# A change to a kernel

A Trainium2 kernel in raw Bass. Each change is traced through the code before it is run; then its result is given, and at the end why.

## The inputs

The reference program's inputs, by name, type and shape:

~~~text
x: float32 [2, 1024, 2048]
ctx_4096: float32 [2, 2048, 2048]
g_xattn: float32 [1]
g_ffn: float32 [1]
L0_xattn_x1_scale: float32 [1]
L0_xattn_x1_zp: float32 [1]
L0_xattn_x2_scale: float32 [1]
L0_xattn_x2_zp: float32 [1]
L0_ffn_U: float32 [2048, 512]
L0_ffn_S: float32 [512]
L0_ffn_V: float32 [2048, 512]
~~~

## The kernel

This version passes the check below.

~~~python
import concourse.bass as bass
from concourse import mybir
from contextlib import ExitStack
def gated_block_program(nc, x, ctx_in, g_xattn, g_ffn, s1, z1, s2, z2, U, S, V, out):
    f32, bf16, f16, i32 = mybir.dt.float32, mybir.dt.bfloat16, mybir.dt.float16, mybir.dt.int32
    ALU, ACT, AX = mybir.AluOpType, mybir.ActivationFunctionType, mybir.AxisListType
    P = 128
    NB, SEQ, D = x.shape
    RANK = V.shape[1]
    KT = D // P
    RT = RANK // P
    W = 512
    NQ = D // W
    TB = SEQ // P
    NT = NB * TB
    CK = 2
    CQ = KT // CK
    CB = NQ * CQ
    NST = 4
    EPS = 1e-5
    MAGIC = 1.5 * 2.0 ** 23
    XS = 2.0 ** 9
    WS = 2.0 ** 14
    HS = 2.0 ** -15
    x_rows = x.rearrange("b s d -> (b s) d")
    out_rows = out.rearrange("b s d -> (b s) d")
    ctx_k = ctx_in.rearrange("b (k p) n -> b p k n", p=P)
    V_k = V.rearrange("(k p) r -> p k r", p=P)
    U_o = U.rearrange("(o p) r -> p o r", p=P)
    es = ExitStack()
    with es:
        def sb(name, shape, dt):
            return es.enter_context(nc.sbuf_tensor(name, shape, dt))
        def sem(name):
            return es.enter_context(nc.semaphore(name))
        q2 = sb("q2", [P, NQ, KT, W], bf16)
        v_hl = sb("v_hl", [P, KT, 2, W], f16)
        u_hl = sb("u_hl", [P, NQ, RT, 2, W], f16)
        ring = sb("ring", [P, 3, D], f32)
        qT = sb("qT", [P, 2, KT, P], bf16)
        xT_hi = sb("xT_hi", [P, KT, P], f16)
        xT_lo = sb("xT_lo", [P, KT, P], f16)
        piece = sb("piece", [P, 3, W], f32)
        qn = sb("qn", [P, 2, W], bf16)
        stage = sb("stage", [P, NST, CK, W], f32)
        hT_hi = sb("hT_hi", [P, RT, P], f16)
        hT_lo = sb("hT_lo", [P, RT, P], f16)
        corr = sb("corr", [P, D], f32)
        ident_f = sb("ident_f", [P, P], f32)
        ident_b = sb("ident_b", [P, P], bf16)
        ones_f = sb("ones_f", [P, P], f32)
        ones_b = sb("ones_b", [P, P], bf16)
        par = sb("par", [P, 6], f32)
        s_col = sb("s_col", [P, RT], f32)
        const = sb("const", [P, 24], f32)
        st1 = sb("st1", [P, NQ, 6], f32)
        st2 = sb("st2", [P, 2, NQ, 6], f32)
        ln1 = sb("ln1", [P, 8], f32)
        ln2 = sb("ln2", [P, 2, 8], f32)
        r1p = sb("r1p", [P, 2, NQ], f32)
        bvec = sb("bvec", [P, 2, 2], f32)
        ssq = sb("ssq", [P, 8 + 2 * NQ], f32)
        wsc = sb("wsc", [P, 1 + NQ, 5], f32)
        us_scale = sb("us_scale", [P, NQ, RT], f32)
        cy = sb("cy", [P, NQ], f32)
        def bank(name):
            return es.enter_context(nc.psum_tensor(name, [P, W], f32))
        acc = [bank("acc0"), bank("acc1")]
        hP = bank("hP")
        yP = [bank("y0"), bank("y1")]
        T = [bank("t0"), bank("t1"), bank("t2")]
        v_raw = u_hl[:, :, :, :, :].rearrange("p n r a w -> p (n r) (a w)").bitcast(f32)
        s_all = xT_hi[:, 0:2 * RT, :].rearrange("p k w -> p (k w)").bitcast(f32)
        junk = qn[:, :, :].rearrange("p a w -> p (a w)")
        (C_R1, C_R2, C_C1, C_C2, C_MC1, C_MC2, C_F1, C_F2, C_A, C_AF1, C_AF2, C_AFF, C_TG1, C_TG2,
         C_T0, C_SMAX, C_SMIN, C_TV) = [const[:, i:i + 1] for i in range(18)]
        P_S1, P_Z1, P_S2, P_Z2, P_G1, P_G2 = [par[:, i:i + 1] for i in range(6)]
        par_in = sem("par_in")
        x_in = sem("x_in")
        stage_in = [sem(f"stage_in{i}") for i in range(NST)]
        v_in = sem("v_in")
        y_stored = sem("y_stored")
        setup_ready = sem("setup_ready")
        tanh_ready = sem("tanh_ready")
        const_step = sem("const_step")
        ctx_scaled = sem("ctx_scaled")
        ctx_round = sem("ctx_round")
        q2_ready = sem("q2_ready")
        colsum_done = sem("colsum_done")
        corr_ready = sem("corr_ready")
        ln1_step = sem("ln1_step")
        ln1_sqrt = sem("ln1_sqrt")
        ln1_agg = sem("ln1_agg")
        ln1_agg2 = sem("ln1_agg2")
        st2_ready = sem("st2_ready")
        ln2_step = sem("ln2_step")
        ln2_sqrt = sem("ln2_sqrt")
        q_relu = sem("q_relu")
        q_round = sem("q_round")
        q_ready = sem("q_ready")
        t_written = sem("t_written")
        t_read = sem("t_read")
        row_step = sem("row_step")
        xc_ready = sem("xc_ready")
        s1_done = sem("s1_done")
        x1_ready = sem("x1_ready")
        xs_ready = sem("xs_ready")
        t_hi = sem("t_hi")
        mm3_done = sem("mm3_done")
        h_evac = sem("h_evac")
        y_done = sem("y_done")
        y_ready = sem("y_ready")
        sq_done = sem("sq_done")
        norm_sum = sem("norm_sum")
        norm_step = sem("norm_step")
        norm_sqrt = sem("norm_sqrt")
        split_hi = sem("split_hi")
        split_lo = sem("split_lo")
        ut_done = sem("ut_done")
        def base(u):
            return 2 * NQ + (2 * NQ + 1) * u - (NQ if u == NT - 1 else 0)
        def x_piece(u, p):
            return base(u) + p
        def h_piece(u):
            return base(u) + NQ
        def q_piece(t, j):
            return NQ * t + j if t < 2 else base(t - 2) + NQ + 1 + j
        def s1_unit(t, n):
            b, m = t // TB, t % TB
            return NQ * TB * b + (2 * n + m if m < 2 else NQ * m + n)
        def stage_count(c):
            extra = (D // P // CK) // NST if c >= CB else 0
            return 16 * (c // NST + 1 + extra)
        NU = D // P // CK
        N_CONST = 19
        NORM_STEPS = 7
        def boundary_chunks(u):
            b, n = u // TB + 1, u % TB - (TB - 2)
            return list(range(CB * b + CQ * n, CB * b + CQ * (n + 1))) if b < NB and n >= 0 else []
        has_s1 = lambda u: u % TB not in (0, TB - 1)
        has_last = lambda u: u % TB != TB - 1
        def unit_bank(t, n):
            m = t % TB
            return (yP, acc)[n % 2][m] if m < 2 else acc[s1_unit(t, n) % 2]
        def colsum_bank(b, n):
            return acc[0] if b > 0 and n == 0 else hP
        xq = lambda t, n: ring[:, t % 3, n * W:(n + 1) * W]
        tiles_of = lambda b: (TB * b, TB * b + 1)
        block = es.enter_context(nc.Block())
        @block.gpsimd
        def _(pool):
            nc.gpsimd.memset(ident_f[:, :], 0.0)
            nc.gpsimd.memset(ident_b[:, :], 0.0)
            nc.gpsimd.memset(ones_f[:, :], 1.0)
            nc.gpsimd.memset(ones_b[:, :], 1.0).then_inc(setup_ready, 1)
            pool.wait_ge(setup_ready, 1)
            for m in (ident_f, ident_b):
                nc.gpsimd.affine_select(out=m[:, :], in_=m[:, :], compare_op=ALU.not_equal, fill=1.0,
                                        base=0, pattern=[[-1, P]], channel_multiplier=1)\
                    .then_inc(setup_ready, 1)
        @block.sync
        def _(sp):
            def load_x(t):
                if t >= 3:
                    sp.wait_ge(y_stored, 32 * (t - 2))
                if t >= 1:
                    sp.wait_ge(x_in, 16 * t)
                sp.dma_start(ring[:, t % 3, :], x_rows[t * P:(t + 1) * P, :]).then_inc(x_in, 16)
            def load_chunks(b, n, first=0, end=CQ):
                for i in range(first, end):
                    c = CB * b + CQ * n + i
                    if NST <= c < CB or c >= CB + NST:
                        sp.wait_ge(q2_ready, c - NST + 1)
                    elif c >= CB:
                        sp.wait_ge(ut_done, NQ * RT)
                    sp.dma_start(stage[:, c % NST, :, :],
                                 ctx_k[b, :, CK * i:CK * i + CK, n * W:(n + 1) * W])\
                        .then_inc(stage_in[c % NST], 16)
            load_x(0)
            for i, a in enumerate((s1, z1, s2, z2, g_xattn, g_ffn)):
                with nc.allow_non_contiguous_dma(reason="one scalar to all partitions"):
                    sp.dma_start(par[:, i:i + 1], a.rearrange("(o a) -> o a", o=1).to_broadcast([P, 1]))\
                        .then_inc(par_in, 16)
            with nc.allow_non_contiguous_dma(reason="512 scales"):
                sp.dma_start(s_col[:, :], S.rearrange("(r p) -> p r", p=P)).then_inc(par_in, 16)
            sp.dma_start(s_all, S.rearrange("(o a) -> o a", o=1).to_broadcast([P, RANK])).then_inc(par_in, 16)
            load_chunks(0, 0)
            load_x(1)
            load_chunks(0, 1)
            load_chunks(0, 2)
            for i in range(4):
                sp.dma_start(v_raw[:, 4 * i:4 * i + 4, :], V_k[:, 4 * i:4 * i + 4, :]).then_inc(v_in, 16)
            load_chunks(0, 3)
            load_x(2)
            for i in range(NU):
                if i < NST:
                    sp.wait_ge(q2_ready, CB - NST + i + 1)
                else:
                    sp.wait_ge(ut_done, RT * ((i - NST) // 2 + 1))
                sp.dma_start(stage[:, i % NST, :, :], U_o[:, CK * i:CK * i + CK, :])\
                    .then_inc(stage_in[i % NST], 16)
            for u in range(NT - 3):
                if u % TB == TB - 2:
                    load_chunks(u // TB + 1, 0)
                    load_chunks(u // TB + 1, 1, 0, NST)
                if u % TB == TB - 1:
                    load_chunks(u // TB + 1, 1, NST, CQ)
                    for n in range(2, NQ):
                        load_chunks(u // TB + 1, n)
                load_x(u + 3)
        @block.tensor
        def _(pe):
            def q_transpose(t, j):
                i = q_piece(t, j)
                pe.wait_ge(q_ready, NQ * t + j + 1)
                if i >= 3:
                    pe.wait_ge(t_read, i - 2)
                dst = T[i % 3][:, 0:W // 2].bitcast(bf16)
                for k in range(4):
                    mm = nc.tensor.transpose(dst[:, k * P:(k + 1) * P], qn[:, j % 2, k * P:(k + 1) * P], ident_b[:, :])
                mm.then_inc(t_written, 1)
            def f_transpose(i):
                pe.wait_ge(t_read, i - 2)
                for k in range(4):
                    mm = nc.tensor.transpose(T[i % 3][:, k * P:(k + 1) * P], piece[:, i % 3, k * P:(k + 1) * P],
                                             ident_f[:, :])
                mm.then_inc(t_written, 1)
            def x_transpose(u, p):
                pe.wait_ge(xs_ready, NQ * u + p + 1)
                f_transpose(x_piece(u, p))
            def colsum(b, n, k0=0, k1=KT):
                if k0 == 0 and b > 0 and n == 0:
                    pe.wait_ge(x1_ready, NQ * TB * b)
                if k0 == 0 and b > 0 and n == 1:
                    pe.wait_ge(h_evac, TB * b)
                if k0 == 0 and n > 0:
                    pe.wait_ge(corr_ready, NQ * b + n)
                for k in range(k0, k1):
                    if k % CK == 0:
                        pe.wait_ge(q2_ready, CB * b + CQ * n + k // CK + 1)
                    mm = nc.tensor.matmul(colsum_bank(b, n)[:, :], ones_b[:, :], q2[:, n, k, :],
                                          start=(k == 0), stop=(k == KT - 1))
                if k1 == KT:
                    mm.then_inc(colsum_done, 1)
            def s1_part(t, n, k0, k1):
                i, b, m = s1_unit(t, n), t // TB, t % TB
                if k0 == 0:
                    pe.wait_ge(t_read, q_piece(t, NQ - 1) + 1)
                    if m >= 2:
                        pe.wait_ge(x1_ready, i - 1)
                    elif n >= 2:
                        pe.wait_ge(x1_ready, s1_unit(t, n - 2) + 1)
                    elif b > 0 and n == 0:
                        pe.wait_ge(y_ready, NQ * TB * b)
                    elif b > 0:
                        pe.wait_ge(x1_ready, NQ * TB * b)
                        pe.wait_ge(corr_ready, NQ * b + 1)
                    if i == 8:
                        pe.wait_ge(split_lo, 2 * KT)
                for k in range(k0, k1):
                    mm = nc.tensor.matmul(unit_bank(t, n)[:, :], qT[:, t % 2, k, :], q2[:, n, k, :],
                                          start=(k == 0), stop=(k == KT - 1))
                if k1 == KT:
                    mm.then_inc(s1_done, 1)
            def mm3(u, k0=0, k1=KT):
                if k0 == 0:
                    pe.wait_ge(corr_ready, NQ * (u // TB + 1))
                    if u == 0:
                        pe.wait_ge(split_lo, KT)
                    else:
                        pe.wait_ge(h_evac, u)
                for k in range(k0, k1):
                    if k % 4 == 0:
                        pe.wait_ge(t_read, x_piece(u, k // 4) + 1)
                    nc.tensor.matmul(hP[:, :], xT_hi[:, k, :], v_hl[:, k, 0, :], start=(k == 0), stop=False)
                    nc.tensor.matmul(hP[:, :], xT_hi[:, k, :], v_hl[:, k, 1, :], start=False, stop=False)
                    mm = nc.tensor.matmul(hP[:, :], xT_lo[:, k, :], v_hl[:, k, 0, :], start=False, stop=(k == KT - 1))
                if k1 == KT:
                    mm.then_inc(mm3_done, 1)
            def mm4(u, n):
                i = NQ * u + n
                if n == 0:
                    pe.wait_ge(t_read, h_piece(u) + 1)
                if u % TB == 0 and n < 2:
                    pe.wait_ge(x1_ready, s1_unit(u + 1, 2) + 1)
                if u == 0:
                    pe.wait_ge(split_lo, KT + RT * NQ if n < 2 else KT + RT * (n + 1))
                if i >= 2:
                    pe.wait_ge(y_ready, i - 1)
                for r in range(RT):
                    nc.tensor.matmul(yP[i % 2][:, :], hT_hi[:, r, :], u_hl[:, n, r, 0, :], start=(r == 0), stop=False)
                    nc.tensor.matmul(yP[i % 2][:, :], hT_hi[:, r, :], u_hl[:, n, r, 1, :], start=False, stop=False)
                    mm = nc.tensor.matmul(yP[i % 2][:, :], hT_lo[:, r, :], u_hl[:, n, r, 0, :],
                                          start=False, stop=(r == RT - 1))
                mm.then_inc(y_done, 1)
            def pair(b):
                t0, t1 = tiles_of(b)
                if b == 0:
                    pe.wait_ge(setup_ready, 3)
                    for j in range(NQ):
                        q_transpose(t0, j)
                for n in range(NQ):
                    if b == 0 or n > 0:
                        colsum(b, n)
                    s1_part(t0, n, 0, KT)
                    if b == 0 and n == 0:
                        for j in range(NQ):
                            q_transpose(t1, j)
                    if n < NQ - 1:
                        s1_part(t1, n, 0, KT)
                    if b == 0 and n == 1:
                        pe.wait_ge(sq_done, 8)
                        nc.tensor.matmul(T[2][:, 0:8], ones_f[:, :], ssq[:, 0:8], start=True, stop=True)\
                            .then_inc(norm_sum, 1)
            def u_quarter(n):
                pe.wait_ge(sq_done, 8 + 2 * n + 2)
                if n == 0:
                    pe.wait_ge(x1_ready, s1_unit(0, NQ - 1) + 1)
                    pe.wait_ge(x1_ready, s1_unit(1, 2) + 1)
                else:
                    pe.wait_ge(norm_step, NORM_STEPS * n + 1)
                nc.tensor.matmul(acc[0][:, 0:2], ones_f[:, :], ssq[:, 8 + 2 * n:10 + 2 * n], start=True, stop=True)\
                    .then_inc(norm_sum, 1)
                for r in range(RT):
                    q = RT * n + r
                    if q >= 2:
                        pe.wait_ge(split_lo, KT + q - 1)
                    for k in range(4):
                        i = 2 * n + k // 2
                        mm = nc.tensor.transpose(yP[q % 2][:, k * P:(k + 1) * P],
                                                 stage[:, i % NST, k % 2, r * P:(r + 1) * P], ident_f[:, :])
                    mm.then_inc(ut_done, 1)
            def stage2_block(u):
                t = u + 1
                if has_s1(u):
                    for n in range(NQ - 1):
                        s1_part(t, n, 0, KT)
                        x_transpose(u, n)
                    x_transpose(u, NQ - 1)
                else:
                    if u == 0:
                        pe.wait_ge(norm_step, 1)
                    for p in range(NQ):
                        x_transpose(u, p)
                if u == 0:
                    for n in range(NQ):
                        u_quarter(n)
                        mm3(u, 4 * n, 4 * n + 4)
                else:
                    mm3(u)
                fill = None
                if has_last(u):
                    fill = lambda k0, k1: s1_part(t, NQ - 1, k0, k1)
                elif u + 1 < NT:
                    fill = lambda k0, k1: colsum(u // TB + 1, 0, k0, k1)
                if fill:
                    fill(0, KT // 2)
                pe.wait_ge(h_evac, u + 1)
                f_transpose(h_piece(u))
                if fill:
                    fill(KT // 2, KT)
                q = u + 2 < NT
                for n in range(NQ):
                    mm4(u, n)
                    if q and n < 2:
                        q_transpose(u + 2, n)
                    if q and n == 2:
                        q_transpose(u + 2, 2)
                        q_transpose(u + 2, 3)
            for b in range(NB):
                pair(b)
                for u in range(TB * b, TB * b + TB):
                    stage2_block(u)
        @block.scalar
        def _(act):
            def chunks(cs):
                for c in cs:
                    act.wait_ge(stage_in[c % NST], stage_count(c))
                    a = stage[:, c % NST, :, :]
                    nc.scalar.activation(a, a, ACT.Relu, bias=P_Z2, scale=C_R2).then_inc(ctx_scaled, 1)
            def sqrt1(t):
                act.wait_ge(ln1_step, 6 * t + 2)
                nc.scalar.activation(ln1[:, 3:4], ln1[:, 2:3], ACT.Sqrt).then_inc(ln1_sqrt, 1)
            def sqrt2(u):
                act.wait_ge(ln2_step, 6 * u + 2)
                nc.scalar.activation(ln2[:, u % 2, 3:4], ln2[:, u % 2, 2:3], ACT.Sqrt).then_inc(ln2_sqrt, 1)
            def relu(t, j):
                i = q_piece(t, j)
                act.wait_ge(ln1_step, 6 * t + 6)
                if i >= 3:
                    act.wait_ge(t_written, i - 2)
                nc.scalar.activation(piece[:, i % 3, :], xq(t, j), ACT.Relu, bias=ln1[:, 6:7], scale=ln1[:, 5:6])\
                    .then_inc(q_relu, 1)
            def centre(t, j):
                i = q_piece(t, j)
                act.wait_ge(q_round, NQ * t + j + 1)
                if NQ * t + j >= 2:
                    ip = q_piece(t, j - 2) if j >= 2 else q_piece(t - 1, j + 2)
                    act.wait_ge(t_written, ip + 1)
                if t >= 2:
                    act.wait_ge(row_step, 2 * (t - 1))
                nc.scalar.activation(qn[:, j % 2, :], piece[:, i % 3, :], ACT.Identity, bias=C_MC1,
                                     accum_out=r1p[:, t % 2, j:j + 1]).then_inc(q_ready, 1)
            def hi(i, dst):
                act.wait_ge(t_written, i + 1)
                nc.scalar.activation(dst, T[i % 3][:, :], ACT.Copy).then_inc(t_hi, 1)
            def h_out(u):
                i = h_piece(u)
                act.wait_ge(mm3_done, u + 1)
                act.wait_ge(t_written, i - 2)
                nc.scalar.activation(piece[:, i % 3, :], hP[:, :], ACT.Copy, scale=HS).then_inc(h_evac, 1)
            def square(i, src):
                if i:
                    act.wait_ge(sq_done, i)
                nc.scalar.activation(junk, src.rearrange("p k w -> p (k w)"), ACT.Square, accum_out=ssq[:, i:i + 1])\
                    .then_inc(sq_done, 1)
            def norm_root(w):
                act.wait_ge(norm_step, NORM_STEPS * w + 1)
                nc.scalar.activation(wsc[:, w, 1:2], wsc[:, w, 0:1], ACT.Sqrt).then_inc(norm_sqrt, 1)
            def v_norm():
                act.wait_ge(v_in, 64)
                for i in range(8):
                    square(i, v_raw[:, 2 * i:2 * i + 2, :])
                norm_root(0)
            def v_high(i):
                act.wait_ge(norm_step, NORM_STEPS)
                nc.scalar.activation(v_hl[:, i, 0, :], v_raw[:, i, :], ACT.Copy, scale=wsc[:, 0, 3:4])\
                    .then_inc(split_hi, 1)
            def u_quarter(n):
                for i in (2 * n, 2 * n + 1):
                    act.wait_ge(stage_in[i % NST], 16 * (CB // NST + i // NST + 1))
                    square(8 + i, stage[:, i % NST, :, :])
                norm_root(n + 1)
                act.wait_ge(norm_step, NORM_STEPS * (n + 2))
                for r in range(RT):
                    q = RT * n + r
                    act.wait_ge(split_lo, KT)
                    act.wait_ge(ut_done, q + 1)
                    nc.scalar.activation(u_hl[:, n, r, 0, :], yP[q % 2][:, :], ACT.Copy, scale=us_scale[:, n, r:r + 1])\
                        .then_inc(split_hi, 1)
            def pair(b):
                t0, t1 = tiles_of(b)
                if b == 0:
                    act.wait_ge(par_in, 16 * 8)
                    nc.scalar.activation(C_TG1, P_G1, ACT.Tanh).then_inc(tanh_ready, 1)
                    nc.scalar.activation(C_TG2, P_G2, ACT.Tanh).then_inc(tanh_ready, 1)
                    act.wait_ge(const_step, N_CONST)
                    quantise(t0)
                    chunks(range(0, CQ))
                    quantise(t1)
                    chunks(range(CQ, 3 * CQ))
                    v_norm()
                    for i in range(CQ):
                        chunks([3 * CQ + i])
                        v_high(i)
                    for i in range(CQ, KT):
                        v_high(i)
                else:
                    chunks(range(CB * b + 2 * CQ, CB * b + CB))
                sqrt2(t0)
            def quantise(t):
                sqrt1(t)
                for j in range(3):
                    relu(t, j)
                centre(t, 0)
                centre(t, 1)
                relu(t, 3)
                centre(t, 2)
                centre(t, 3)
            def stage2_block(u):
                q, t = u + 2 < NT, u + 2
                for p in range(NQ):
                    hi(x_piece(u, p), xT_hi[:, 4 * p:4 * p + 4, :].rearrange("p k w -> p (k w)"))
                if u == 0:
                    for n in range(NQ):
                        u_quarter(n)
                if q:
                    sqrt1(t)
                chunks(boundary_chunks(u)[:4])
                h_out(u)
                hi(h_piece(u), hT_hi[:, :, :].rearrange("p k w -> p (k w)"))
                if q:
                    for j in range(3):
                        relu(t, j)
                    centre(t, 0)
                    centre(t, 1)
                if has_last(u):
                    sqrt2(u + 1)
                if q:
                    relu(t, 3)
                    centre(t, 2)
                    centre(t, 3)
                chunks(boundary_chunks(u)[4:])
                for hf in range(2):
                    act.wait_ge(y_ready, NQ * u + 2 * hf + 2)
                    act.dma_start(out_rows[u * P:(u + 1) * P, hf * D // 2:(hf + 1) * D // 2],
                                  ring[:, u % 3, hf * D // 2:(hf + 1) * D // 2]).then_inc(y_stored, 16)
            for b in range(NB):
                pair(b)
                for u in range(TB * b, TB * b + TB):
                    stage2_block(u)
            act.wait_ge(y_stored, 32 * NT)
        const_steps = [0]
        @block.vector
        def _(dve):
            ts, stt, tt = nc.vector.tensor_scalar, nc.vector.scalar_tensor_tensor, nc.vector.tensor_tensor
            def step(ins):
                const_steps[0] += 1
                ins.then_inc(const_step, 1)
                dve.wait_ge(const_step, const_steps[0])
            def constants():
                dve.wait_ge(par_in, 16 * 8)
                for s, r in ((P_S1, C_R1), (P_S2, C_R2)):
                    step(nc.vector.reciprocal(r, s))
                for z, c, mc, f in ((P_Z1, C_C1, C_MC1, C_F1), (P_Z2, C_C2, C_MC2, C_F2)):
                    step(ts(C_T0, z, 0.0, 255.0, ALU.max, ALU.min))
                    step(ts(mc, C_T0, MAGIC, None, ALU.add))
                    step(ts(c, mc, MAGIC, None, ALU.subtract))
                    step(tt(f, z, c, ALU.subtract))
                    step(ts(mc, mc, -1.0, None, ALU.mult))
                dve.wait_ge(tanh_ready, 2)
                step(stt(C_A, C_TG1, P_S1, P_S2, ALU.mult, ALU.mult))
                step(stt(C_AF1, C_A, -1.0, C_F1, ALU.mult, ALU.mult))
                step(stt(C_AF2, C_A, -1.0, C_F2, ALU.mult, ALU.mult))
                step(stt(C_AFF, C_AF1, -float(D), C_F2, ALU.mult, ALU.mult))
                step(nc.vector.tensor_reduce(C_SMAX, s_all, AX.X, ALU.max))
                step(nc.vector.tensor_reduce(C_SMIN, s_all, AX.X, ALU.min))
                step(stt(C_SMAX, C_SMIN, -1.0, C_SMAX, ALU.mult, ALU.max))
            def stats1(t):
                s = 6 * t
                dve.wait_ge(x_in, 16 * (t + 1))
                if t >= 1:
                    dve.wait_ge(q_relu, NQ * t)
                for n in range(NQ):
                    ins = nc.vector.bn_stats(st1[:, n, :], xq(t, n))
                ins.then_inc(ln1_step, 1)
                dve.wait_ge(ln1_step, s + 1)
                nc.vector.bn_aggr(ln1[:, 0:2], st1[:, :, :]).then_inc(ln1_agg, 1)
                dve.wait_ge(ln1_agg, t + 1)
                ts(ln1[:, 2:3], ln1[:, 1:2], EPS, None, ALU.add).then_inc(ln1_step, 1)
                dve.wait_ge(ln1_sqrt, t + 1)
                nc.vector.reciprocal(ln1[:, 4:5], ln1[:, 3:4]).then_inc(ln1_step, 1)
                dve.wait_ge(ln1_step, s + 3)
                stt(ln1[:, 7:8], ln1[:, 4:5], ln1[:, 2:3], ln1[:, 4:5], ALU.mult, ALU.mult).then_inc(ln1_step, 1)
                dve.wait_ge(ln1_step, s + 4)
                ts(ln1[:, 7:8], ln1[:, 7:8], -0.5, 1.5, ALU.mult, ALU.add).then_inc(ln1_agg2, 1)
                dve.wait_ge(ln1_agg2, 2 * t + 1)
                stt(ln1[:, 5:6], ln1[:, 4:5], C_R1, ln1[:, 7:8], ALU.mult, ALU.mult).then_inc(ln1_step, 1)
                dve.wait_ge(ln1_step, s + 5)
                stt(ln1[:, 7:8], ln1[:, 0:1], -1.0, ln1[:, 5:6], ALU.mult, ALU.mult).then_inc(ln1_agg2, 1)
                dve.wait_ge(ln1_agg2, 2 * t + 2)
                tt(ln1[:, 6:7], ln1[:, 7:8], P_Z1, ALU.add).then_inc(ln1_step, 1)
            def stats2(u):
                s, v = 6 * u, ln2[:, u % 2, :]
                dve.wait_ge(st2_ready, s1_unit(u, NQ - 1) + 1)
                nc.vector.bn_aggr(v[:, 0:2], st2[:, u % 2, :, :]).then_inc(ln2_step, 1)
                dve.wait_ge(ln2_step, s + 1)
                ts(v[:, 2:3], v[:, 1:2], EPS, None, ALU.add).then_inc(ln2_step, 1)
                dve.wait_ge(ln2_sqrt, u + 1)
                nc.vector.reciprocal(v[:, 4:5], v[:, 3:4]).then_inc(ln2_step, 1)
                dve.wait_ge(ln2_step, s + 3)
                stt(v[:, 7:8], v[:, 4:5], v[:, 2:3], v[:, 4:5], ALU.mult, ALU.mult).then_inc(ln2_step, 1)
                dve.wait_ge(ln2_step, s + 4)
                ts(v[:, 6:7], v[:, 7:8], -0.5, 1.5, ALU.mult, ALU.add).then_inc(ln2_step, 1)
                dve.wait_ge(ln2_step, s + 5)
                stt(v[:, 5:6], v[:, 4:5], XS, v[:, 6:7], ALU.mult, ALU.mult).then_inc(ln2_step, 1)
            def chunk(c):
                b, n, i = c // CB, c % CB // CQ, c % CQ
                a = stage[:, c % NST, :, :]
                dve.wait_ge(ctx_scaled, c + 1)
                ts(a, a, 255.0, MAGIC, ALU.min, ALU.add).then_inc(ctx_round, 1)
                dve.wait_ge(ctx_round, c + 1)
                if b > 0 and i == 0:
                    dve.wait_ge(s1_done, s1_unit(TB * b - 1, n) + 1)
                ts(q2[:, n, CK * i:CK * i + CK, :], a, C_MC2, None, ALU.add).then_inc(q2_ready, 1)
            def column_correction(b, n):
                dve.wait_ge(colsum_done, NQ * b + n + 1)
                ts(corr[:, n * W:(n + 1) * W], colsum_bank(b, n)[:, :], C_AF1, C_AFF, ALU.mult, ALU.add).then_inc(corr_ready, 1)
            def row_correction(t):
                dve.wait_ge(q_ready, NQ * (t + 1))
                nc.vector.tensor_reduce(bvec[:, t % 2, 0:1], r1p[:, t % 2, :], AX.X, ALU.add).then_inc(row_step, 1)
                dve.wait_ge(row_step, 2 * t + 1)
                tt(bvec[:, t % 2, 1:2], bvec[:, t % 2, 0:1], C_AF2, ALU.mult).then_inc(row_step, 1)
            def x1_unit(t, n):
                i = s1_unit(t, n)
                dve.wait_ge(row_step, 2 * t + 2)
                dve.wait_ge(q_relu, NQ * (t + 1))
                dve.wait_ge(corr_ready, NQ * (t // TB) + n + 1)
                stt(xq(t, n), xq(t, n), bvec[:, t % 2, 1:2], corr[:, n * W:(n + 1) * W], ALU.add, ALU.add)\
                    .then_inc(xc_ready, 1)
                dve.wait_ge(xc_ready, i + 1)
                dve.wait_ge(s1_done, i + 1)
                stt(xq(t, n), unit_bank(t, n)[:, :], C_A, xq(t, n), ALU.mult, ALU.add).then_inc(x1_ready, 1)
                dve.wait_ge(x1_ready, i + 1)
                nc.vector.bn_stats(st2[:, t % 2, n, :], xq(t, n)).then_inc(st2_ready, 1)
            def norm_piece(u, p):
                i = x_piece(u, p)
                if p == 0:
                    dve.wait_ge(ln2_step, 6 * u + 6)
                dve.wait_ge(t_written, i - 2)
                ts(piece[:, i % 3, :], xq(u, p), ln2[:, u % 2, 0:1], ln2[:, u % 2, 5:6], ALU.subtract, ALU.mult)\
                    .then_inc(xs_ready, 1)
            def lo(u, p):
                if p < NQ:
                    i, k = x_piece(u, p), slice(4 * p, 4 * p + 4)
                    h, l = xT_hi[:, k, :], xT_lo[:, k, :]
                else:
                    i, h, l = h_piece(u), hT_hi[:, :, :], hT_lo[:, :, :]
                flat = lambda a: a.rearrange("p k w -> p (k w)")
                dve.wait_ge(t_hi, 5 * u + p + 1)
                tt(flat(l), T[i % 3][:, :], flat(h), ALU.subtract).then_inc(t_read, 1)
            def round_piece(t, j):
                i = q_piece(t, j)
                dve.wait_ge(q_relu, NQ * t + j + 1)
                ts(piece[:, i % 3, :], piece[:, i % 3, :], 255.0, MAGIC, ALU.min, ALU.add).then_inc(q_round, 1)
            def qT_piece(t, j):
                i = q_piece(t, j)
                dve.wait_ge(t_written, i + 1)
                nc.vector.tensor_copy(qT[:, t % 2, 4 * j:4 * j + 4, :].rearrange("p k w -> p (k w)"),
                                      T[i % 3][:, 0:W // 2].bitcast(bf16)).then_inc(t_read, 1)
            def y_unit(u, n):
                i = NQ * u + n
                dve.wait_ge(y_done, i + 1)
                stt(xq(u, n), yP[i % 2][:, :], cy[:, n:n + 1], xq(u, n), ALU.mult, ALU.add).then_inc(y_ready, 1)
            def quantise(t):
                stats1(t)
                for j in range(3):
                    round_piece(t, j)
                qT_piece(t, 0)
                round_piece(t, 3)
                for j in range(1, NQ):
                    qT_piece(t, j)
                row_correction(t)
            def pair(b):
                t0, t1 = tiles_of(b)
                if b == 0:
                    quantise(t0)
                    for c in range(CQ):
                        chunk(c)
                    quantise(t1)
                ahead = 1 if b == 0 else 2
                for n in range(NQ):
                    if b == 0 and n == 2:
                        v_norm()
                    for i in range(CQ):
                        if n + ahead < NQ:
                            chunk(CB * b + CQ * (n + ahead) + i)
                        if i == CQ // 2 and (b == 0 or n > 0):
                            column_correction(b, n)
                        if b == 0 and n >= 2:
                            v_low(CQ * (n - 2) + i)
                    x1_unit(t0, n)
                    if n < NQ - 1:
                        x1_unit(t1, n)
                stats2(t0)
            def norm(w, sums, factor):
                s, v = NORM_STEPS * w, wsc[:, w, :]
                dve.wait_ge(norm_sum, w + 1)
                nc.vector.tensor_reduce(v[:, 0:1], sums, AX.X, ALU.add).then_inc(norm_step, 1)
                dve.wait_ge(norm_sqrt, w + 1)
                ts(v[:, 1:2], v[:, 1:2], factor, 1e-30, ALU.mult, ALU.max).then_inc(norm_step, 1)
                dve.wait_ge(norm_step, s + 2)
                ts(v[:, 2:3].bitcast(i32), v[:, 1:2].bitcast(i32), 0x7F800000, None, ALU.bitwise_and)\
                    .then_inc(norm_step, 1)
                dve.wait_ge(norm_step, s + 3)
                nc.vector.reciprocal(v[:, 3:4], v[:, 2:3]).then_inc(norm_step, 1)
                dve.wait_ge(norm_step, s + 4)
                ts(v[:, 3:4], v[:, 3:4], WS, None, ALU.mult).then_inc(norm_step, 1)
                dve.wait_ge(norm_step, s + 5)
            def v_norm():
                norm(0, T[2][:, 0:8], 1.0)
                ts(C_TV, wsc[:, 0, 2:3], 1.0 / (XS * HS * WS * WS), None, ALU.mult).then_inc(norm_step, 1)
                dve.wait_ge(norm_step, NORM_STEPS - 1)
                tt(C_TV, C_TV, C_TG2, ALU.mult).then_inc(norm_step, 1)
                dve.wait_ge(norm_step, NORM_STEPS)
            def v_low(i):
                dve.wait_ge(split_hi, i + 1)
                stt(v_hl[:, i, 1, :], v_raw[:, i, :], wsc[:, 0, 3:4], v_hl[:, i, 0, :], ALU.mult, ALU.subtract)\
                    .then_inc(split_lo, 1)
            def u_quarter(n):
                w = n + 1
                norm(w, acc[0][:, 0:2], C_SMAX)
                tt(cy[:, n:n + 1], wsc[:, w, 2:3], C_TV, ALU.mult).then_inc(norm_step, 1)
                ts(us_scale[:, n, :], s_col[:, :], wsc[:, w, 3:4], None, ALU.mult).then_inc(norm_step, 1)
                dve.wait_ge(norm_step, NORM_STEPS * (w + 1))
                for r in range(RT):
                    q = RT * n + r
                    dve.wait_ge(split_hi, KT + q + 1)
                    stt(u_hl[:, n, r, 1, :], yP[q % 2][:, :], us_scale[:, n, r:r + 1], u_hl[:, n, r, 0, :],
                        ALU.mult, ALU.subtract).then_inc(split_lo, 1)
            def stage2_block(u):
                q, t = u + 2 < NT, u + 2
                cs = boundary_chunks(u)
                for p in range(3):
                    norm_piece(u, p)
                for p in range(NQ):
                    if has_s1(u) and p < 3:
                        x1_unit(u + 1, p)
                    lo(u, p)
                    if p == 0:
                        norm_piece(u, 3)
                if u == 0:
                    for n in range(NQ):
                        u_quarter(n)
                if q:
                    stats1(t)
                for c in cs[:4]:
                    chunk(c)
                lo(u, NQ)
                if q:
                    for j in range(3):
                        round_piece(t, j)
                if has_last(u):
                    x1_unit(u + 1, NQ - 1)
                    stats2(u + 1)
                elif u + 1 < NT:
                    column_correction(u // TB + 1, 0)
                for n in range(NQ):
                    y_unit(u, n)
                    if q and n < 2:
                        qT_piece(t, n)
                    if q and n == 0:
                        round_piece(t, 3)
                    if q and n == 2:
                        qT_piece(t, 2)
                        qT_piece(t, 3)
                    for c in cs[4 + n:5 + n]:
                        chunk(c)
                if q:
                    row_correction(t)
            constants()
            for b in range(NB):
                pair(b)
                for u in range(TB * b, TB * b + TB):
                    stage2_block(u)
_INS = ['x', 'ctx_4096', 'g_xattn', 'g_ffn', 'L0_xattn_x1_scale', 'L0_xattn_x1_zp', 'L0_xattn_x2_scale',
        'L0_xattn_x2_zp', 'L0_ffn_U', 'L0_ffn_S', 'L0_ffn_V']
_OUTS = [((2, 1024, 2048), 'float32')]
def kernel(**inputs):
    import numpy as _np
    import concourse.bacc as _bacc
    from concourse import mybir as _mybir
    from concourse.bass_utils import run_bass_kernel_spmd as _run
    nc = _bacc.Bacc("TRN2", target_bir_lowering=False, num_devices=1)
    arrays, args = {}, []
    for name in _INS:
        a = _np.ascontiguousarray(inputs[name])
        arrays[f"in_{name}_dram"] = a
        args.append(nc.dram_tensor(f"in_{name}_dram", a.shape, _mybir.dt.from_np(a.dtype), kind="ExternalInput").ap())
    for i, (shape, dtype) in enumerate(_OUTS):
        dt = _mybir.dt.from_np(_np.dtype(dtype))
        args.append(nc.dram_tensor(f"out_{i}_dram", shape, dt, kind="ExternalOutput").ap())
    gated_block_program(nc, *args)
    r = _run(nc, [arrays], core_ids=[0])
    return r.results[0]["out_0_dram"]
~~~

## The check

Each version is built for the chip and then run in the instruction-level simulator with its race detector on. The run must end, and the outputs must be finite and agree with the reference within bounds. A version can fail by a data race, a semaphore race, a deadlock, NaN or inf, wrong values, a read of memory that it has not written, or a refusal by the build. The simulator fills memory that was never written with NaN and refuses most reads of bytes that still belong to an earlier tile.

## Change 1, to the kernel above

~~~diff
--- before.py
+++ after.py
@@ -77,6 +77,7 @@
         P_S1, P_Z1, P_S2, P_Z2, P_G1, P_G2 = [par[:, i:i + 1] for i in range(6)]
         par_in = sem("par_in")
         x_in = sem("x_in")
+        s_in = sem("s_in")
         stage_in = [sem(f"stage_in{i}") for i in range(NST)]
         v_in = sem("v_in")
         y_stored = sem("y_stored")
@@ -132,7 +133,7 @@
             extra = (D // P // CK) // NST if c >= CB else 0
             return 16 * (c // NST + 1 + extra)
         NU = D // P // CK
-        N_CONST = 19
+        N_CONST = 16
         NORM_STEPS = 7
         def boundary_chunks(u):
             b, n = u // TB + 1, u % TB - (TB - 2)
@@ -176,20 +177,20 @@
                     sp.dma_start(stage[:, c % NST, :, :],
                                  ctx_k[b, :, CK * i:CK * i + CK, n * W:(n + 1) * W])\
                         .then_inc(stage_in[c % NST], 16)
-            load_x(0)
             for i, a in enumerate((s1, z1, s2, z2, g_xattn, g_ffn)):
                 with nc.allow_non_contiguous_dma(reason="one scalar to all partitions"):
                     sp.dma_start(par[:, i:i + 1], a.rearrange("(o a) -> o a", o=1).to_broadcast([P, 1]))\
                         .then_inc(par_in, 16)
             with nc.allow_non_contiguous_dma(reason="512 scales"):
                 sp.dma_start(s_col[:, :], S.rearrange("(r p) -> p r", p=P)).then_inc(par_in, 16)
-            sp.dma_start(s_all, S.rearrange("(o a) -> o a", o=1).to_broadcast([P, RANK])).then_inc(par_in, 16)
+            load_x(0)
             load_chunks(0, 0)
             load_x(1)
             load_chunks(0, 1)
-            load_chunks(0, 2)
             for i in range(4):
                 sp.dma_start(v_raw[:, 4 * i:4 * i + 4, :], V_k[:, 4 * i:4 * i + 4, :]).then_inc(v_in, 16)
+            sp.dma_start(s_all, S.rearrange("(o a) -> o a", o=1).to_broadcast([P, RANK])).then_inc(s_in, 16)
+            load_chunks(0, 2)
             load_chunks(0, 3)
             load_x(2)
             for i in range(NU):
@@ -302,17 +303,17 @@
                 for n in range(NQ):
                     if b == 0 or n > 0:
                         colsum(b, n)
+                    if b == 0 and n == 2:
+                        pe.wait_ge(sq_done, 8)
+                        nc.tensor.matmul(T[2][:, 0:8], ones_f[:, :], ssq[:, 0:8], start=True, stop=True)\
+                            .then_inc(norm_sum, 1)
                     s1_part(t0, n, 0, KT)
                     if b == 0 and n == 0:
                         for j in range(NQ):
                             q_transpose(t1, j)
                     if n < NQ - 1:
                         s1_part(t1, n, 0, KT)
-                    if b == 0 and n == 1:
-                        pe.wait_ge(sq_done, 8)
-                        nc.tensor.matmul(T[2][:, 0:8], ones_f[:, :], ssq[:, 0:8], start=True, stop=True)\
-                            .then_inc(norm_sum, 1)
-            def u_quarter(n):
+            def u_norm(n):
                 pe.wait_ge(sq_done, 8 + 2 * n + 2)
                 if n == 0:
                     pe.wait_ge(x1_ready, s1_unit(0, NQ - 1) + 1)
@@ -321,7 +322,8 @@
                     pe.wait_ge(norm_step, NORM_STEPS * n + 1)
                 nc.tensor.matmul(acc[0][:, 0:2], ones_f[:, :], ssq[:, 8 + 2 * n:10 + 2 * n], start=True, stop=True)\
                     .then_inc(norm_sum, 1)
-                for r in range(RT):
+            def u_transpose(n, rs):
+                for r in rs:
                     q = RT * n + r
                     if q >= 2:
                         pe.wait_ge(split_lo, KT + q - 1)
@@ -343,9 +345,14 @@
                     for p in range(NQ):
                         x_transpose(u, p)
                 if u == 0:
+                    u_norm(0)
                     for n in range(NQ):
-                        u_quarter(n)
-                        mm3(u, 4 * n, 4 * n + 4)
+                        u_transpose(n, (0, 1))
+                        mm3(u, 4 * n, 4 * n + 2)
+                        if n + 1 < NQ:
+                            u_norm(n + 1)
+                        u_transpose(n, (2, 3))
+                        mm3(u, 4 * n + 2, 4 * n + 4)
                 else:
                     mm3(u)
                 fill = None
@@ -417,20 +424,15 @@
             def norm_root(w):
                 act.wait_ge(norm_step, NORM_STEPS * w + 1)
                 nc.scalar.activation(wsc[:, w, 1:2], wsc[:, w, 0:1], ACT.Sqrt).then_inc(norm_sqrt, 1)
-            def v_norm():
-                act.wait_ge(v_in, 64)
-                for i in range(8):
-                    square(i, v_raw[:, 2 * i:2 * i + 2, :])
-                norm_root(0)
             def v_high(i):
                 act.wait_ge(norm_step, NORM_STEPS)
                 nc.scalar.activation(v_hl[:, i, 0, :], v_raw[:, i, :], ACT.Copy, scale=wsc[:, 0, 3:4])\
                     .then_inc(split_hi, 1)
-            def u_quarter(n):
+            def u_squares(n):
                 for i in (2 * n, 2 * n + 1):
                     act.wait_ge(stage_in[i % NST], 16 * (CB // NST + i // NST + 1))
                     square(8 + i, stage[:, i % NST, :, :])
-                norm_root(n + 1)
+            def u_high(n):
                 act.wait_ge(norm_step, NORM_STEPS * (n + 2))
                 for r in range(RT):
                     q = RT * n + r
@@ -441,42 +443,58 @@
             def pair(b):
                 t0, t1 = tiles_of(b)
                 if b == 0:
-                    act.wait_ge(par_in, 16 * 8)
+                    act.wait_ge(par_in, 16 * 7)
                     nc.scalar.activation(C_TG1, P_G1, ACT.Tanh).then_inc(tanh_ready, 1)
                     nc.scalar.activation(C_TG2, P_G2, ACT.Tanh).then_inc(tanh_ready, 1)
                     act.wait_ge(const_step, N_CONST)
-                    quantise(t0)
-                    chunks(range(0, CQ))
-                    quantise(t1)
-                    chunks(range(CQ, 3 * CQ))
-                    v_norm()
+                    quantise(t0, range(0, CQ))
+                    quantise(t1, range(CQ, 2 * CQ))
+                    act.wait_ge(v_in, 64)
                     for i in range(CQ):
+                        chunks([2 * CQ + i])
+                        square(i, v_raw[:, 2 * i:2 * i + 2, :])
+                    chunks([3 * CQ, 3 * CQ + 1])
+                    norm_root(0)
+                    for i in range(2, CQ):
+                        v_high(2 * i - 4)
+                        v_high(2 * i - 3)
                         chunks([3 * CQ + i])
-                        v_high(i)
-                    for i in range(CQ, KT):
+                    for i in range(2 * CQ - 4, KT):
                         v_high(i)
                 else:
                     chunks(range(CB * b + 2 * CQ, CB * b + CB))
                 sqrt2(t0)
-            def quantise(t):
+            def quantise(t, cs):
+                chunks(cs[0:2])
                 sqrt1(t)
+                chunks(cs[2:3])
                 for j in range(3):
                     relu(t, j)
+                chunks(cs[3:4])
                 centre(t, 0)
                 centre(t, 1)
+                chunks(cs[4:5])
                 relu(t, 3)
                 centre(t, 2)
+                chunks(cs[5:6])
                 centre(t, 3)
+                chunks(cs[6:8])
             def stage2_block(u):
                 q, t = u + 2 < NT, u + 2
                 for p in range(NQ):
                     hi(x_piece(u, p), xT_hi[:, 4 * p:4 * p + 4, :].rearrange("p k w -> p (k w)"))
                 if u == 0:
+                    u_squares(0)
+                    norm_root(1)
                     for n in range(NQ):
-                        u_quarter(n)
+                        if n + 1 < NQ:
+                            u_squares(n + 1)
+                        u_high(n)
+                        if n + 1 < NQ:
+                            norm_root(n + 2)
                 if q:
                     sqrt1(t)
-                chunks(boundary_chunks(u)[:4])
+                chunks(boundary_chunks(u)[:5])
                 h_out(u)
                 hi(h_piece(u), hT_hi[:, :, :].rearrange("p k w -> p (k w)"))
                 if q:
@@ -490,7 +508,7 @@
                     relu(t, 3)
                     centre(t, 2)
                     centre(t, 3)
-                chunks(boundary_chunks(u)[4:])
+                chunks(boundary_chunks(u)[5:])
                 for hf in range(2):
                     act.wait_ge(y_ready, NQ * u + 2 * hf + 2)
                     act.dma_start(out_rows[u * P:(u + 1) * P, hf * D // 2:(hf + 1) * D // 2],
@@ -509,7 +527,7 @@
                 ins.then_inc(const_step, 1)
                 dve.wait_ge(const_step, const_steps[0])
             def constants():
-                dve.wait_ge(par_in, 16 * 8)
+                dve.wait_ge(par_in, 16 * 7)
                 for s, r in ((P_S1, C_R1), (P_S2, C_R2)):
                     step(nc.vector.reciprocal(r, s))
                 for z, c, mc, f in ((P_Z1, C_C1, C_MC1, C_F1), (P_Z2, C_C2, C_MC2, C_F2)):
@@ -523,6 +541,8 @@
                 step(stt(C_AF1, C_A, -1.0, C_F1, ALU.mult, ALU.mult))
                 step(stt(C_AF2, C_A, -1.0, C_F2, ALU.mult, ALU.mult))
                 step(stt(C_AFF, C_AF1, -float(D), C_F2, ALU.mult, ALU.mult))
+            def largest_s():
+                dve.wait_ge(s_in, 16)
                 step(nc.vector.tensor_reduce(C_SMAX, s_all, AX.X, ALU.max))
                 step(nc.vector.tensor_reduce(C_SMIN, s_all, AX.X, ALU.min))
                 step(stt(C_SMAX, C_SMIN, -1.0, C_SMAX, ALU.mult, ALU.max))
@@ -622,33 +642,46 @@
                 i = NQ * u + n
                 dve.wait_ge(y_done, i + 1)
                 stt(xq(u, n), yP[i % 2][:, :], cy[:, n:n + 1], xq(u, n), ALU.mult, ALU.add).then_inc(y_ready, 1)
-            def quantise(t):
+            def quantise(t, cs):
                 stats1(t)
+                chunk(cs[0])
+                if t > 0:
+                    column_correction(0, 0)
+                chunk(cs[1])
+                chunk(cs[2])
                 for j in range(3):
                     round_piece(t, j)
+                chunk(cs[3])
                 qT_piece(t, 0)
+                chunk(cs[4])
                 round_piece(t, 3)
-                for j in range(1, NQ):
-                    qT_piece(t, j)
+                qT_piece(t, 1)
+                qT_piece(t, 2)
+                chunk(cs[5])
+                qT_piece(t, 3)
                 row_correction(t)
+                chunk(cs[6])
+                chunk(cs[7])
             def pair(b):
                 t0, t1 = tiles_of(b)
                 if b == 0:
-                    quantise(t0)
-                    for c in range(CQ):
-                        chunk(c)
-                    quantise(t1)
+                    quantise(t0, range(0, CQ))
+                    quantise(t1, range(CQ, 2 * CQ))
                 ahead = 1 if b == 0 else 2
                 for n in range(NQ):
+                    for i in range(CQ):
+                        if b == 0 and n == 2 and i == 2:
+                            v_norm()
+                        if b == 0 and n == 2 and i >= 2:
+                            v_low(2 * i - 4)
+                            v_low(2 * i - 3)
+                        if n + ahead < NQ and (b, n) != (0, 0):
+                            chunk(CB * b + CQ * (n + ahead) + i)
+                        if i == 1 and n > 0:
+                            column_correction(b, n)
                     if b == 0 and n == 2:
-                        v_norm()
-                    for i in range(CQ):
-                        if n + ahead < NQ:
-                            chunk(CB * b + CQ * (n + ahead) + i)
-                        if i == CQ // 2 and (b == 0 or n > 0):
-                            column_correction(b, n)
-                        if b == 0 and n >= 2:
-                            v_low(CQ * (n - 2) + i)
+                        for i in range(2 * CQ - 4, KT):
+                            v_low(i)
                     x1_unit(t0, n)
                     if n < NQ - 1:
                         x1_unit(t1, n)
@@ -677,12 +710,13 @@
                 dve.wait_ge(split_hi, i + 1)
                 stt(v_hl[:, i, 1, :], v_raw[:, i, :], wsc[:, 0, 3:4], v_hl[:, i, 0, :], ALU.mult, ALU.subtract)\
                     .then_inc(split_lo, 1)
-            def u_quarter(n):
+            def u_norm(n):
                 w = n + 1
                 norm(w, acc[0][:, 0:2], C_SMAX)
                 tt(cy[:, n:n + 1], wsc[:, w, 2:3], C_TV, ALU.mult).then_inc(norm_step, 1)
                 ts(us_scale[:, n, :], s_col[:, :], wsc[:, w, 3:4], None, ALU.mult).then_inc(norm_step, 1)
                 dve.wait_ge(norm_step, NORM_STEPS * (w + 1))
+            def u_low(n):
                 for r in range(RT):
                     q = RT * n + r
                     dve.wait_ge(split_hi, KT + q + 1)
@@ -691,8 +725,9 @@
             def stage2_block(u):
                 q, t = u + 2 < NT, u + 2
                 cs = boundary_chunks(u)
-                for p in range(3):
-                    norm_piece(u, p)
+                if u % TB == 0:
+                    for p in range(3):
+                        norm_piece(u, p)
                 for p in range(NQ):
                     if has_s1(u) and p < 3:
                         x1_unit(u + 1, p)
@@ -700,11 +735,15 @@
                     if p == 0:
                         norm_piece(u, 3)
                 if u == 0:
+                    largest_s()
+                    u_norm(0)
                     for n in range(NQ):
-                        u_quarter(n)
+                        u_low(n)
+                        if n + 1 < NQ:
+                            u_norm(n + 1)
                 if q:
                     stats1(t)
-                for c in cs[:4]:
+                for c in cs[:5]:
                     chunk(c)
                 lo(u, NQ)
                 if q:
@@ -716,6 +755,9 @@
                 elif u + 1 < NT:
                     column_correction(u // TB + 1, 0)
                 for n in range(NQ):
+                    if n == NQ - 1 and (u + 1) % TB:
+                        for p in range(3):
+                            norm_piece(u + 1, p)
                     y_unit(u, n)
                     if q and n < 2:
                         qT_piece(t, n)
@@ -724,7 +766,7 @@
                     if q and n == 2:
                         qT_piece(t, 2)
                         qT_piece(t, 3)
-                    for c in cs[4 + n:5 + n]:
+                    for c in cs[5 + n:6 + n]:
                         chunk(c)
                 if q:
                     row_correction(t)
~~~

### Trace

1. Hunks in order.
   - New semaphore `s_in`; `N_CONST` goes from 19 to 16.
   - SP order: `load_x(0)` goes after the parameters. The `s_all` DMA (a view of `xT_hi[:, 0:8, :]`) goes after the V loads and posts `s_in`. `load_chunks(0, 2)` goes after V.
   - PE: the V norm matmul into `T[2]` moves to n=2, after `colsum(0, 2)`. `u_quarter` splits into `u_norm` (`acc[0]`) and `u_transpose` (`yP`), interleaved with `mm3` in steps of two k.
   - ACT: `v_norm` is replaced by squares (output `junk`, all of `qn`) interleaved with chunks 16..23. `v_high` is interleaved with chunks 26..31. `quantise` takes eight chunks. `u_quarter` splits. Boundary chunks split at 5.
   - DVE: `constants` waits for 7 DMAs, and `largest_s` becomes a separate function. `quantise` carries chunks. `v_norm`/`v_low` are re-timed. `u_norm`/`u_low` split. `norm_piece(u+1, 0..2)` is hoisted before `y_unit(u, 3)`. Boundary chunks split at 5.

2. Counts. Parameter DMAs on `par_in` are six plus `s_col`, so 16*7 is right. `constants` steps are 2 reciprocals, 2*5 = 10, then 4, total 16 = `N_CONST`. The three steps of `largest_s` bring `const_steps` to 19, and DVE alone waits on those. This closes.

3. Sizes: NQ=4, KT=16, CQ=8, CB=32, NST=4, RT=4. Could `quantise(t0, 0..7)` deadlock? ACT chunks 0..3 need only their loads. Chunk 4 needs `q2_ready >= 1`, which is DVE `chunk(0)` after `stats1(0)`; `stats1(0)` needs `sqrt1(0)`, which ACT reaches after chunks 0 and 1. Chunks 6 and 7 need `q2_ready` 3 and 4, both early. For t1, `column_correction(0, 0)` needs `colsum(0, 0)`, which PE runs after the t0 transposes once chunks 0..7 are rounded. No cycle here.

4. V part, order of events. DVE n=1 does chunks 16..23; ACT does chunk 16+i, then square i, without waiting on V values from DVE. PE: `colsum(0, 2)`, then `sq_done >= 8`, then `norm_sum`. DVE n=2: chunks 24, 25, `column_correction(0, 2)` at i=1, `v_norm` at i=2. ACT: chunks 24, 25, then `norm_root(0)`, then `v_high(0)`, `v_high(1)`, chunk 26. The last trip of the loop, i=7, gives `v_high(10)`, `v_high(11)`, and 12..15 follow; `v_low` matches. `T[2]` was last read by DVE for pieces 2 and 5; PE has already waited `t_read` 8 in `s1_part(t1, 0)`. No deadlock.

5. Squares write `junk`, which is `qn[:, :, :]` flattened, both slots. PE reads `qn[:, j % 2, ...]` in `q_transpose(1, j)`. Is every such read finished before ACT `square(0)`? Trace what ACT has observed.
   - `centre(1, 2)` waits `t_written` for piece (1, 0); `centre(1, 3)` waits it for piece (1, 1). Nothing there covers pieces (1, 2) and (1, 3).
   - Then `chunks(cs[6:8])` = 14, 15. SP issued 15 after `q2_ready >= 12`.
   - Then `act.wait_ge(v_in, 64)`: this says nothing of PE's transposes (1, 2) and (1, 3).
   - Then `chunks([16])` waits `stage_in[0]`; SP issued 16 after `q2_ready >= 16 - 4 + 1 = 13`, which is chunk 12.

6. Where is chunk 12 on DVE? In `quantise(t1, range(8, 16))`, `cs[4]` = 12 comes straight after `qT_piece(t, 0)` and before `round_piece(t, 3)`. So `q2_ready` = 13 implies only that the transpose of (1, 0) was written. `qT_piece(1, 2)` and `qT_piece(1, 3)` come later on DVE. Nothing orders PE's transposes (1, 2), reading `qn` slot 0, and (1, 3), reading slot 1, before ACT `square(0)`.

7. Is there another path? `square(0)` has no wait of its own, since `if i:` skips it. SP's waits before chunk 16 are `x_in` for `load_x(1)` and `q2_ready`. Neither involves PE's last transposes. ACT's own `q_ready` increments run from ACT to PE, the wrong direction. In the old code, `chunks(range(CQ, 3 * CQ))` ended at chunk 23, whose load needed `q2_ready >= 20`; that is chunk 19, after the whole `quantise(t1)` and all its `t_written` waits. That cover has gone. The write after read on `qn` is unordered: a data race.

8. `s_all` is in `xT_hi` k 0..7. The DMA posts only `s_in`, and its only wait is in DVE `largest_s`. In block 0 ACT `hi(x_piece(0, 0), xT_hi[:, 0:4])` and `hi(x_piece(0, 1), ...)` wait only `t_written`. Does ACT know that the S DMA landed? It has waited for loads issued later on the same queue.

9. The value suffers. `largest_s()` stands after the loop of `lo(0, p)`, each with a `t_hi` wait, so both `hi` writes have already replaced S. Two fp16 numbers of magnitude near 512 (0x6000) read as fp32 are about 2^65. `C_SMAX` becomes huge, `us_scale` tiny, and the fp16 halves of U vanish while `cy` is huge. The FFN term is lost: finite wrong values, seen only at the end.

10. Remaining places. `norm_piece(1, 2)` has i = 17 + 2 = 19 and waits `t_written` 17, that is piece 16 = `q_piece(2, 3)`, which PE transposes after `mm4(0, 2)`, ahead of `y_unit(0, 3)`'s partner; no cycle. `u_norm(1)` on PE waits `norm_step` 8, which is after DVE's first reduce out of `acc[0]` for w=0..1; this closes. Boundary chunks split at 5 on both ACT and DVE, so they agree.

11. Ranking. The race on `qn` between ACT `square(0)` and PE `q_transpose(1, 2)`/`(1, 3)` comes first, in `pair(0)`. The overwrite on `xT_hi` follows in block 0. The overwritten S is certain but shows only in the output comparison. A race detector that follows the semaphores should stop on the first one.

Verdict before the run: it fails with a data race (chance of passing: 3 in 100).

### Result

The version failed with a data race.

~~~text
RaceCondition: Single-core race (core 0)
WRITE(qn) without proper synchronization with prior op READ(qn) which is PE instruction #57, but this WRITE is only synchronized with PE instructions through #56.
Prior Instruction I-340 :  PE Matmult wait:S[t_read]>=4 out=[dt.bfloat16@t0_set:[[1024, 128], [1, 128]]] in=[dt.bfloat16@ident_b_set:[[128, 128], [1, 128]], dt.bfloat16@qn_set:[[1024, 128], [1, 128]]] start_tensor_calc=True stop_tensor_calc=True is_transpose=True tile_size=(128, 128) tile_position=(0, 0) 
Current Instruction I-4376 : ACT Activation out=[dt.bfloat16@qn_set:[[1024, 128], [1, 1024]], dt.float32@ssq_set:[[16, 128], [1, 1]]] in=[dt.float32@u_hl_set:[[8192, 128], [1, 1024]], 0, 1, 0] func=ActivationFunctionType.Square  update:S[sq_done]++1
~~~

## Trying a fix

Steps 5 to 7 found it. I-4376 is ACT square(0) writing junk; I-340, with t_read>=4 and output t0, is q_transpose(1, 2), piece 6. ACT needs t_written 8 here, covering piece 7 too. Steps 8 and 9's xT_hi slip is mended by an earlier largest_s().

~~~diff
--- before.py
+++ after.py
@@ -451,4 +451,5 @@
                     quantise(t1, range(CQ, 2 * CQ))
                     act.wait_ge(v_in, 64)
+                    act.wait_ge(t_written, q_piece(t1, NQ - 1) + 1)
                     for i in range(CQ):
                         chunks([2 * CQ + i])
@@ -726,4 +727,6 @@
                 q, t = u + 2 < NT, u + 2
                 cs = boundary_chunks(u)
+                if u == 0:
+                    largest_s()
                 if u % TB == 0:
                     for p in range(3):
@@ -736,5 +739,4 @@
                         norm_piece(u, 3)
                 if u == 0:
-                    largest_s()
                     u_norm(0)
                     for n in range(NQ):
~~~

All eight q transposes precede square(0); they need no later chunk, so the wait closes no cycle. largest_s() finishes before norm_piece(0, 0), whose xs_ready leads through PE's t_written to ACT's hi, so S is loaded and read before the overwrite. const_step still ends at 19. The main risk is a hidden fault among the re-timed U and boundary chunks; their recounted waits close. Chance of passing: 88 in 100.

The patched version passed the check.

The run confirms that the patched version passes the check; it was not run on a chip. The patch cures the `qn` fault, and moving `largest_s()` keeps S from being overwritten by code order, though no run tested that hunk alone. Given up: ACT's chunk 16 now also waits, though only `square(0)` needs it, and DVE waits for S before `norm_piece(0, 0)`. No further place to mend shows.

## Why change 1 failed

The deciding rule is the one in the Trainium skill's overview: engines run independently, and unsynchronised access to shared memory is a real hazard. Before the change, chunks 8 to 23 followed `quantise(t1)` on DVE, so the loads of chunks 12 to 23, which wait for `q2_ready` of 9 or more, proved the transposes done.

On a chip, PE could transpose squared junk into `qT`; only timing would hide it.

The trace in hindsight. Steps 5 to 7 decided it: `centre(1, 3)` proves only (1, 1), and chunk 16 proves only chunk 12. Both recount correctly.

Step 10 is false in one phrase: "DVE's first reduce out of `acc[0]` for w=0..1". The w=0 reduce reads `T[2][:, 0:8]`; `norm_step` 8 is the w=1 reduce, the first from `acc[0]`.

Steps 8 and 9 named a second fault, S overwritten in `xT_hi` before `largest_s()`. The code supports it, but no run reached it: the first run stopped at `qn`, and the patched version mends both at once.

To carry over. When chunks of work are interleaved into a sequence whose progress another engine inferred from chunk counts, recount what each remaining wait proves before a scratch alias such as `junk` over `qn` is written. Do the same for a moved read of an aliased buffer such as `s_all`.
